# A change to a kernel

A Trainium2 kernel in raw Bass. Each change is traced through the code before it is run; then its result is given, and at the end why.

## The inputs

From the reference program:

~~~python
kernel_name = 'mk_seq_preln_d1_jaxref_r8_4fbdae'
_drawn_inputs = setup_inputs
def setup_inputs(seed: int=0):
    np.random.seed(seed)
    _w = jnp.asarray
    def _L0_attn_setup():
        import jax, jax.numpy as jnp
        import numpy as np
        DIM = 128
        NHEAD = 16
        HEAD_DIM = DIM // NHEAD
        def _rotate_half(t):
            h = t.shape[-1] // 2
            return jnp.concatenate([-t[..., h:], t[..., :h]], axis=-1)
        key = jax.random.key(seed)
        ks = jax.random.split(key, 5)
        B, N = (4, 256)
        return {'x': jax.random.normal(ks[0], (B, N, DIM), dtype=jnp.float32), 'qkv_w': jax.random.normal(ks[1], (3 * DIM, DIM), dtype=jnp.float32) * 0.02, 'qkv_b': jax.random.normal(ks[2], (3 * DIM,), dtype=jnp.float32) * 0.02, 'proj_w': jax.random.normal(ks[3], (DIM, DIM), dtype=jnp.float32) * 0.02, 'proj_b': jax.random.normal(ks[4], (DIM,), dtype=jnp.float32) * 0.02}
    _L0_attn_in = _L0_attn_setup()
    def _L0_ffn_setup():
        import jax, jax.numpy as jnp
        import numpy as np
        B, S, H, E = (2, 1024, 128, 8)
        SCALE = 0.5
        key = jax.random.key(seed)
        k1, k2 = jax.random.split(key)
        x = jax.random.normal(k1, (B, S, H), dtype=jnp.float32)
        gate_w = jax.random.normal(k2, (E, H), dtype=jnp.float32) * 0.02
        coeff = SCALE * (1.0 + 0.05 * jnp.arange(E, dtype=jnp.float32))
        expert_w = coeff[:, None, None] * jnp.eye(H, dtype=jnp.float32)
        return {'x': x, 'gate_w': gate_w, 'expert_w': expert_w}
    _L0_ffn_in = _L0_ffn_setup()
    _d = {'L0_attn_x': _L0_attn_in['x'], 'L0_attn_qkv_w': _L0_attn_in['qkv_w'], 'L0_attn_qkv_b': _L0_attn_in['qkv_b'], 'L0_attn_proj_w': _L0_attn_in['proj_w'], 'L0_attn_proj_b': _L0_attn_in['proj_b'], 'L0_ffn_gate_w': _L0_ffn_in['gate_w'], 'L0_ffn_expert_w': _L0_ffn_in['expert_w']}
    _x0 = _d['L0_attn_x']
    _d['L0_attn_x'] = jax.random.normal(jax.random.fold_in(jax.random.key(seed), 1), (4, 1024, 128), dtype=_x0.dtype)
    del _x0
    return _d
def setup_inputs(seed=0):
    import zlib
    import numpy as np
    out = dict(_drawn_inputs(seed))
    spreads = {}
    factors = {'L0_attn_qkv_w': 8.0, 'L0_attn_qkv_b': 8.0, 'L0_attn_proj_w': 8.0, 'L0_attn_proj_b': 2.721}
    for name, (base, spread) in spreads.items():
        noise = np.random.default_rng([zlib.crc32(name.encode()), seed]).standard_normal(out[name].shape)
        drawn = base * np.exp(spread * noise) if base else spread * noise
        out[name] = jnp.asarray(drawn.astype(out[name].dtype))
    for name, factor in factors.items():
        out[name] = (out[name] * factor).astype(out[name].dtype)
    return out
~~~

## The kernel

This version passes the check below. Parts that the changes do not touch are left out, as marked.

~~~python
import concourse.bass as bass
from concourse import mybir
from contextlib import ExitStack
P = 128
B, N, D = 4, 1024, 128
H, HD = 16, 8
E = 8
TILES = B * N // P
TPB = N // P
HALF = 512
UT = HALF // P
HEADS = B * H
SCALE = float(HD) ** -0.5
EPS = 1e-5
OR = HD + 1
CG = 32
Q_PARTS = [0, 1, 2, 0, 1, 0]
K_PARTS = [0, 0, 0, 1, 1, 2]
SPLITS = 3
SROWS = len(Q_PARTS) * HD
CROWS = SROWS + SPLITS
GROUPS_C = P // HD
HALF_R = HALF // GROUPS_C
BLOCK = N // GROUPS_C
QH = 4
QUADS = HEADS // QH
STEPS = 32
LAG_S = 8
LUMP = 4
S_OFF = STEPS + LAG_S
V_OFF = S_OFF + LUMP
T_DEN = V_OFF + STEPS + 3
T_MAX = STEPS + 1
SLOTS = 16
EV = E // 2
def layer_kernel(nc, x, qkv_w, qkv_b, proj_w, proj_b, gate_w, expert_w, ident_rot_c, cos_c, sin_c, rank_c, out, parts, heads_t, rden_t):
    f32, bf16 = mybir.dt.float32, mybir.dt.bfloat16
    ALU, ACT, AX = mybir.AluOpType, mybir.ActivationFunctionType, mybir.AxisListType
    ctx = ExitStack()
    with ctx:
        def sb(name, shape, dt=f32):
            return ctx.enter_context(nc.sbuf_tensor(name, shape, dt))
        def pb(name, shape, dt=f32):
            return ctx.enter_context(nc.psum_tensor(name, shape, dt))
        def sem(name):
            return ctx.enter_context(nc.semaphore(name))
# ... lines 47 to 72 left out
        xn = sb("xn", [P, 2, UT, D])
        xn_t = sb("xn_t", [P, 2, HALF])
        rc = sb("rc", [P, 2, 2, HALF])
        rope = sb("rope", [P, 2, HALF])
        res1 = sb("res1", [P, 2, HALF])
        split_sb = sb("split_sb", [P, 2, SPLITS, HALF], bf16)
        q_mx = sb("q_mx", [P, 4, N], bf16)
        k_mx = sb("k_mx", [P, 4, N], bf16)
        q_sc = sb("q_sc", [P, 4, N], bf16)
        k_sc = sb("k_sc", [P, 4, N], bf16)
        prob = sb("prob", [P, SLOTS, 2, HALF])
        v_ring = sb("v_ring", [P, 2, TPB, QH, CG])
        mx = sb("mx", [P, 2, QH, TPB, 2])
        mneg = sb("mneg", [P, 2, QH, TPB])
        mres = sb("mres", [P, 2, QH, TPB])
        zeros = sb("zeros", [P, QH, TPB])
# ... lines 89 to 91 left out
        den = sb("den", [QH * GROUPS_C, 2, BLOCK])
        rden = sb("rden", [QH * GROUPS_C, 2, BLOCK])
# ... lines 94 to 110 left out
        sel2 = prob[:, 6:8, :, :].rearrange("p g a (b c d) -> p g (a b) c d", c=2, d=D)
        ps_nat = [pb(f"ps_nat{i}", [P, HALF]) for i in range(2)]
        ps_s = [pb(f"ps_s{i}", [P, 2 * HALF]) for i in range(2)]
        ps_o = pb("ps_o", [P, HALF])
        ps_m = pb("ps_m", [P, HALF])
        ps_mt = ps_m[0:QH * SPLITS * TPB, 0:P // 2].bitcast(bf16)
        s_x0, s_x, s_const, s_wqkv, s_wtail, s_ones = sem("first_batch_loaded"), sem("x_loaded"), sem("consts_loaded"), sem("qkv_w_loaded"), sem("tail_w_loaded"), sem("ones_set")
        s_idbf, s_rows, s_eps = sem("ident_bf_made"), sem("tail_rows_loaded"), sem("eps_set")
        s_pgt_ps, s_pgt_sb, s_ewt_ps, s_ewt_sb = sem("pw_gw_t_in_psum"), sem("pw_gw_t_in_sbuf"), sem("ew_t_in_psum"), sem("ew_t_in_sbuf")
        s_wt_ps, s_wt_sb = sem("w_t_in_psum"), sem("w_t_in_sbuf")
        s_bn, s_mv, s_std, s_rstd = sem("bn_stats"), sem("mean_var"), sem("std"), sem("rstd")
        s_xn, s_xt_ps, s_xt_sb = sem("xn_made"), sem("xn_t_in_psum"), sem("xn_t_in_sbuf")
        s_qk_ps, s_v_ps, s_rc, s_v_sb = sem("qk_in_psum"), sem("v_in_psum"), sem("rotary_products"), sem("v_in_sbuf")
        s_rope, s_hi, s_res, s_mid, s_lo = sem("rope_made"), sem("high_part"), sem("first_residue"), sem("middle_part"), sem("low_part")
        s_parts = [sem("parts_stored_even"), sem("parts_stored_odd")]
        s_mstack = [sem("max_stack_even"), sem("max_stack_odd")]
        s_sstack = [sem("score_stack_even"), sem("score_stack_odd")]
        s_nat, s_mx, s_neg, s_mh, s_mr, s_mm, s_msp = sem("max_scores_in_psum"), sem("max_taken"), sem("max_negated"), sem("max_high"), sem("max_residue"), sem("max_middle"), sem("max_split")
        s_mt_ps, s_mt_sb = sem("max_rows_in_psum"), sem("max_rows_in_sbuf")
        s_mrow = [sem("max_rows_placed_even"), sem("max_rows_placed_odd")]
        s_sc, s_exp, s_pv, s_vr, s_o = sem("scores_in_psum"), sem("exp_done"), sem("lump_done"), sem("v_ring_filled"), sem("half_in_sbuf")
        s_den, s_rd, s_rdst = sem("den_loaded"), sem("den_inverted"), sem("rden_stored")
        s_xb, s_den_last, s_rdst_last = sem("x_biased"), sem("last_den_loaded"), sem("last_rden_stored")
        t_at = [sem("attn_staged_even"), sem("attn_staged_odd")]
        t_an, t_y_ps = sem("attn_normalised"), sem("proj_in_psum")
        t_x1, t_bn, t_mv, t_std, t_rstd, t_z = sem("x1_made"), sem("t_bn_stats"), sem("t_mean_var"), sem("t_std"), sem("t_rstd"), sem("z_made")
        t_zt_ps, t_zt_sb, t_g_ps = sem("z_t_in_psum"), sem("z_t_in_sbuf"), sem("gate_in_psum")
        t_hit, t_best, t_rnk, t_brnk, t_oh = sem("best_hit"), sem("best_score"), sem("ranked"), sem("best_rank"), sem("onehot_made")
        t_x1z, t_e_ps, t_selV, t_selA = sem("x1_plus_z"), sem("experts_in_psum"), sem("selected_by_vector"), sem("selected_by_scalar")
        t_s4, t_s2, t_s1, t_out = sem("summed_to_4"), sem("summed_to_2"), sem("summed_to_1"), sem("out_made")
        s_ost = [sem("first_half_stored"), sem("second_half_stored")]
        s_out = sem("out_stored")
        out_t = out.rearrange("b (t p) d -> p (b t) d", p=P)
        block = ctx.enter_context(nc.Block())
        def at(t, off, base, it):
            q, u = divmod(t - off, STEPS)
            if isinstance(base, int) and not 0 <= base + q < QUADS:
                return None, 0, 0, 0
            return base + q, q % 2, it + q // 2, u
        def turns(eng, turn, peel=1):
            turn(0, 0, 2 * peel * STEPS)
            with eng.Fori(peel, QUADS // 2) as it:
                turn(it * 2, it, 2 * STEPS)
            turn(QUADS, QUADS // 2, T_DEN + 1)
        def sums_at(rows, g):
            return rows.rearrange("c (j n) -> c j n", j=H)[:, bass.ds((g % (H // QH)) * QH, QH), bass.ds((g // (H // QH)) * BLOCK, BLOCK)]
        def need(eng, semaphore, count):
            if not isinstance(count, int) or count > 0:
                eng.wait_ge(semaphore, count)
        UNITS = TILES // UT
        STATS = [(0, TPB), (TPB, TILES)]
        def units(eng, unit, peel=0):
            for n in range(2 * peel):
                unit(n, n % 2, 2)
            with eng.Fori(peel, UNITS // 2 - 1) as it:
                for g in range(2):
                    unit(it * 2 + g, g, 2)
            unit(UNITS - 2, 0, 1)
            unit(UNITS - 1, 1, 0)
        @block.sync
        def _(sp):
            sp.dma_start(x_sb[:, 0:TPB, :], x[0].rearrange("(t p) d -> p t d", p=P)).then_inc(s_x0, 16)
            sp.dma_start(x_sb[:, TPB:TILES, :], x[1:B].rearrange("b (t p) d -> p (b t) d", p=P)).then_inc(s_x, 16)
            sp.dma_start(w_nat[:, :, :], qkv_w.rearrange("(c p) d -> p c d", p=P)).then_inc(s_wqkv, 16)
            sp.dma_start(b_cols[:, :], qkv_b[0:2 * D].rearrange("(c p) -> p c", p=P), allow_slow_non_contiguous=True).then_inc(s_wqkv, 16)
            sp.dma_start(ident_rot[:, :, :], ident_rot_c).then_inc(s_wqkv, 16)
            sp.dma_start(pw_nat[:, :], proj_w).then_inc(s_wtail, 16)
            sp.dma_start(gw_nat[:, :], gate_w).then_inc(s_wtail, 16)
            sp.dma_start(ew_nat[:, :, :], expert_w.rearrange("e f h -> f e h")).then_inc(s_wtail, 16)
            sp.dma_start(cos_t[:, :], cos_c).then_inc(s_const, 16)
            sp.dma_start(sin_t[:, :], sin_c).then_inc(s_const, 16)
            sp.dma_start(vb_row[:, :], qkv_b[2 * D:3 * D].rearrange("(a d) -> a d", a=1).broadcast_to((P, D))).then_inc(s_const, 16)
            sp.dma_start(pb_row[:, :], proj_b.rearrange("(a d) -> a d", a=1).broadcast_to((P, D))).then_inc(s_rows, 16)
            sp.dma_start(rank[:, :, :], rank_c).then_inc(s_rows, 16)
            def park(f):
                for s in range(SPLITS):
                    for qk in range(2):
                        if s == 0:
                            sp.wait_ge(s_hi, f * 2 + qk + 1)
                        elif s == 1:
                            sp.wait_ge(s_mid, f * 2 + qk + 1)
                        else:
                            sp.wait_ge(s_lo, f * 2 + qk + 1)
                        sp.dma_start(parts[qk, :, s, :, bass.ds(f * HALF, HALF)], split_sb[:, qk, s, :]).then_inc(s_parts[qk], 16)
            def parked(units_done):
                for qk in range(2):
                    sp.wait_ge(s_parts[qk], 16 * SPLITS * (units_done + 1))
            def load_stacks(g, par, q_to, k_to, signal):
                for j in range(QH):
                    h = (g % (H // QH)) * QH + j
                    row, pair = 64 * (j % 2), par * 2 + j // 2
                    for s in range(SPLITS):
                        k = SPLITS - s
                        rows = slice(row + K_PARTS.index(s) * HD, row + (K_PARTS.index(s) + k) * HD)
                        col = bass.ds((g // (H // QH)) * N, N)
                        sp.dma_start(q_to[rows, pair, :], parts[0, bass.ds(h, 1), 0:k, :, col].rearrange("a s d n -> (a s d) n")).then_inc(signal, 16)
                        sp.dma_start(k_to[rows, pair, :], parts[1, bass.ds(h, 1), s, :, col].broadcast_to((k, HD, N))).then_inc(signal, 16)
            def store_half(g, half, k):
                sp.wait_ge(s_o, g * 2 + half + 1)
                for j in range(QH):
                    tok = ((g % (H // QH)) * QH + j) * (N // QH) + (g // (H // QH)) * BLOCK
                    sp.dma_start(heads_t[half * 8:(half + 1) * 8, :, bass.ds(tok, BLOCK)].rearrange("c o r -> o c r"),
                                 o_sb[j * CG:j * CG + OR, half, :].rearrange("o (c r) -> o c r", r=BLOCK)).then_inc(s_ost[half], 16)
            def feed(g, par, k, last=False):
                if not last:
                    need(sp, s_nat, g * STEPS * 2)
                    load_stacks(g + 1, 1 - par, q_mx, k_mx, s_mstack[1 - par])
                need(sp, s_sc, (g - 1) * STEPS)
                load_stacks(g, par, q_sc, k_sc, s_sstack[par])
                if not isinstance(g, int) or g > 0:
                    store_half(g - 1, 0, k)
                sp.wait_ge(s_mt_sb, g + 1)
                for j in range(QH):
                    row = 64 * (j % 2) + SROWS
                    for s in range(SPLITS):
                        src = (j * SPLITS + s) * TPB
                        sp.dma_start(q_sc[row + s:row + s + 1, par * 2 + j // 2, :].rearrange("a (t q) -> a t q", q=P),
                                     ms_t[src:src + TPB, par, :]).then_inc(s_mrow[par], 16)
                if not isinstance(g, int) or g > 0:
                    store_half(g - 1, 1, k)
            for f in range(2):
                park(f)
            parked(2)
            load_stacks(0, 0, q_mx, k_mx, s_mstack[0])
            with sp.Fori(2, UNITS) as f:
                park(f)
            sp.wait_ge(s_ones, 1)
            parked(UNITS)
            for g in range(2):
                feed(g, g, 0)
            with sp.Fori(1, QUADS // 2 - 1) as it:
                for g in range(2):
                    feed(it * 2 + g, g, it)
            for g in range(QUADS - 2, QUADS):
                feed(g, g % 2, 0, g == QUADS - 1)
            for half in range(2):
                store_half(QUADS - 1, half, 0)
            def stage(n, g):
                tok = bass.ds(n * HALF, HALF)
                sp.dma_start(a_raw[:, g, :], heads_t[:, 0:HD, tok]).then_inc(t_at[g], 16)
                sp.dma_start(a_rden[:, g, :], rden_t[:, tok].rearrange("c (a n) -> c a n", a=1).broadcast_to((GROUPS_C, HD, HALF))).then_inc(t_at[g], 16)
            sp.wait_ge(s_rdst, 16 * (QUADS - 1))
            for n in range(2):
                stage(n, n)
            for half in range(2):
                sp.wait_ge(s_ost[half], 16 * QH * QUADS)
            sp.dma_start(den[:, 1, :], sums_at(heads_t[:, HD, :], QUADS - 1)).then_inc(s_den_last, 16)
            sp.wait_ge(s_rd, QUADS)
            sp.dma_start(sums_at(rden_t, QUADS - 1), rden[:, 1, :]).then_inc(s_rdst_last, 16)
            sp.wait_ge(s_rdst_last, 16)
            def store(n, g, ahead):
                if ahead == 2:
                    sp.wait_ge(t_an, n + 1)
                    stage(n + 2, g)
                sp.wait_ge(t_out, n + 1)
                sp.dma_start(out_t[:, bass.ds(n * UT, UT), :], y_all[:, bass.ds(n * UT, UT), :]).then_inc(s_out, 16)
            units(sp, store)
            sp.wait_ge(s_out, 16 * UNITS)
        @block.gpsimd
        def _(pool):
            nc.gpsimd.memset(eps_c[:, :], EPS).then_inc(s_eps, 1)
            for qk in range(2):
                nc.gpsimd.memset(credit[:, qk:qk + 1], 0.0).then_inc(s_parts[qk], 16 * SPLITS)
            nc.gpsimd.memset(credit[:, 4:5], 0.0).then_inc(s_rope, 2)
            nc.gpsimd.memset(zeros[:, :, :], 0.0)
            nc.gpsimd.memset(v_ring[:, :, :, :, :], 1.0)
            nc.gpsimd.memset(k_sc[:, :, :], 1.0).then_inc(s_ones, 1)
            pool.wait_ge(s_wqkv, 48)
            nc.gpsimd.tensor_copy(ident_bf[:, :], ident).then_inc(s_idbf, 1)
            def residues(f, g, ahead):
                for qk in range(2):
                    pool.wait_ge(s_rc, f * 2 + qk + 1 + 2)
                    nc.gpsimd.tensor_tensor(rope[:, qk, :], rc[:, qk, 0, :], rc[:, qk, 1, :], ALU.add).then_inc(s_rope, 1)
                for qk in range(2):
                    pool.wait_ge(s_hi, f * 2 + qk + 1)
                    nc.gpsimd.tensor_tensor(res1[:, qk, :], rope[:, qk, :], split_sb[:, qk, 0, :], ALU.subtract).then_inc(s_res, 1)
                for qk in range(2):
                    pool.wait_ge(s_mid, f * 2 + qk + 1)
                    nc.gpsimd.tensor_tensor(split_sb[:, qk, 2, :], res1[:, qk, :], split_sb[:, qk, 1, :], ALU.subtract).then_inc(s_lo, 1)
            units(pool, residues)
            pool.wait_ge(s_v_sb, UNITS + 1)
            def values(g, p):
                need(pool, s_pv, (g - 1) * (STEPS // LUMP))
                nc.gpsimd.tensor_copy(v_ring[:, p, :, :, 0:HD], v_all[:, bass.ds((g // (H // QH)) * TPB, TPB), bass.ds((g % (H // QH)) * QH * HD, QH * HD)]
                                      .rearrange("p t (j d) -> p t j d", d=HD)).then_inc(s_vr, 1)
            def split_max(g, p):
                pool.wait_ge(s_neg, g + 1)
                need(pool, s_mt_ps, g - 1)
                nc.gpsimd.tensor_tensor(msp[:, p, :, 0, :], mneg[:, p, :, :], zeros[:, :, :], ALU.subtract).then_inc(s_mh, 1)
                pool.wait_ge(s_mh, g + 1)
                nc.gpsimd.tensor_tensor(mres[:, p, :, :], mneg[:, p, :, :], msp[:, p, :, 0, :], ALU.subtract).then_inc(s_mr, 1)
                pool.wait_ge(s_mr, g + 1)
                nc.gpsimd.tensor_tensor(msp[:, p, :, 1, :], mres[:, p, :, :], zeros[:, :, :], ALU.subtract).then_inc(s_mm, 1)
                pool.wait_ge(s_mm, g + 1)
                nc.gpsimd.tensor_tensor(msp[:, p, :, 2, :], mres[:, p, :, :], msp[:, p, :, 1, :], ALU.subtract).then_inc(s_msp, 1)
            def sums(g, p):
                for half in range(2):
                    pool.wait_ge(s_ost[half], 16 * QH * (g + 1))
                pool.dma_start(den[:, p, :], sums_at(heads_t[:, HD, :], g)).then_inc(s_den, 16)
                pool.wait_ge(s_rd, g + 1)
                pool.dma_start(sums_at(rden_t, g), rden[:, p, :]).then_inc(s_rdst, 16)
            def quad(g, p):
                values(g, p)
                split_max(g, p)
                if not isinstance(g, int) or g > 0:
                    sums(g - 1, 1 - p)
            quad(0, 0)
            pool.wait_ge(s_rows, 32)
            pool.wait_ge(s_xn, UNITS)
            nc.gpsimd.tensor_tensor(x_sb[:, :, :], x_sb[:, :, :], pb_row[:, :].rearrange("p (a d) -> p a d", a=1).broadcast_to((P, TILES, D)), ALU.add).then_inc(s_xb, 1)
            quad(1, 1)
            with pool.Fori(1, QUADS // 2) as it:
                for p in range(2):
                    quad(it * 2 + p, p)
            def normalise(n, g):
                pool.wait_ge(t_at[g], 32 * ((n - g) // 2 + 1))
                nc.gpsimd.tensor_tensor(a_t[:, g, :], a_raw[:, g, :], a_rden[:, g, :], ALU.mult).then_inc(t_an, 1)
            def combine(n, g, ahead):
                pool.wait_ge(t_z, n + 1)
                need(pool, t_out, n - 1)
                nc.gpsimd.tensor_tensor(x1z[:, g, :, :], x1[:, g, :, :], z[:, g, :, :], ALU.add).then_inc(t_x1z, 1)
                for t in range(UT):
                    c = n * UT + t + 1
                    pool.wait_ge(t_selV, c)
                    pool.wait_ge(t_selA, c)
                    nc.gpsimd.tensor_tensor(sel[:, t % 2, 0:4, :], sel[:, t % 2, 0:4, :], sel[:, t % 2, 4:8, :], ALU.add).then_inc(t_s4, 1)
                    pool.wait_ge(t_s4, c)
                    nc.gpsimd.tensor_tensor(sel2[:, g, t, :, :], sel[:, t % 2, 0:2, :], sel[:, t % 2, 2:4, :], ALU.add).then_inc(t_s2, 1)
                    if t == 0 and ahead == 2:
                        normalise(n + 2, g)
# ... lines 341 to 344 left out
        def _(act):
            act.wait_ge(s_ewt_ps, 1)
            nc.scalar.activation(ew_t[:, :, :].rearrange("p e d -> p (e d)"), ps_s[0][:, :], ACT.Copy).then_inc(s_ewt_sb, 1)
            act.wait_ge(s_eps, 1)
            for c, (first, end) in enumerate(STATS):
                act.wait_ge(s_mv, end)
                nc.scalar.activation(std[:, first:end], mv[:, first:end, 1], ACT.Sqrt, bias=eps_c[:, :]).then_inc(s_std, 1)
            def xt_copy(f, g):
                act.wait_ge(s_xt_ps, f + 1)
                nc.scalar.activation(xn_t[:, g, :], ps_m[:, :], ACT.Copy).then_inc(s_xt_sb, 1)
            def high_middle(f, g, ahead):
                for qk in range(2):
                    act.wait_ge(s_rope, f * 2 + qk + 1 + 2)
                    act.wait_ge(s_parts[qk], 16 * SPLITS * (f + 1))
                    nc.scalar.activation(split_sb[:, qk, 0, :], rope[:, qk, :], ACT.Copy).then_inc(s_hi, 1)
                if ahead:
                    xt_copy(f + 1, 1 - g)
                for qk in range(2):
                    act.wait_ge(s_res, f * 2 + qk + 1)
                    nc.scalar.activation(split_sb[:, qk, 1, :], res1[:, qk, :], ACT.Copy).then_inc(s_mid, 1)
            xt_copy(0, 0)
            units(act, high_middle)
            def turn(base, it, steps):
                for t in range(steps):
                    g, par, k, u = at(t, S_OFF, base, it)
                    if g is not None:
                        if u % LUMP == 0:
                            need(act, s_pv, g * (STEPS // LUMP) + u // LUMP - SLOTS // LUMP + 1)
                        act.wait_ge(s_sc, g * STEPS + u + 1)
                        nc.scalar.activation(prob[:, u % SLOTS, :, :].rearrange("p a q -> p (a q)"), ps_s[u % 2][:, :], ACT.Exp, scale=SCALE).then_inc(s_exp, 1)
                    g, par, k, u = at(t, T_MAX, base, it)
                    if g is not None and u == 0:
                        act.wait_ge(s_mt_ps, g + 1)
                        need(act, s_mrow[par], 16 * SPLITS * QH * k)
                        nc.scalar.activation(ms_t[:, par, :], ps_mt, ACT.Copy).then_inc(s_mt_sb, 1)
                    g, par, k, u = at(t, V_OFF + 1, base, it)
                    if g is not None and u % (STEPS // 2) == STEPS // 2 - LUMP:
                        half = u // (STEPS // 2)
                        act.wait_ge(s_pv, (g * 2 + half + 1) * (STEPS // 2 // LUMP))
                        need(act, s_ost[half], 16 * QH * g)
                        nc.scalar.activation(o_sb[:, half, :], ps_o[:, :], ACT.Copy).then_inc(s_o, 1)
            turns(act, turn)
            def root(n, g):
                act.wait_ge(t_mv, n * UT + UT)
                nc.scalar.activation(stdt[:, g, :], mvt[:, g, :, 1], ACT.Sqrt, bias=eps_c[:, :]).then_inc(t_std, 1)
            def z_copy(n, g):
                act.wait_ge(t_zt_ps, n + 1)
                nc.scalar.activation(z_t[:, g, :], ps_m[:, :], ACT.Copy).then_inc(t_zt_sb, 1)
            def select(n, g, t):
                act.wait_ge(t_e_ps, n * UT + t + 1)
                act.wait_ge(t_oh, n + 1)
                need(act, t_s2, n * UT + t - 1)
                for e in range(EV, E):
                    ins = nc.scalar.activation(sel[:, t % 2, e, :], ps_s[t % 2][:, e * D:(e + 1) * D], ACT.Copy, scale=onehot[:, g, t, e:e + 1])
                ins.then_inc(t_selA, 1)
            def tail_unit(n, g, ahead):
                select(n, g, 0)
                select(n, g, 1)
                if ahead:
                    root(n + 1, 1 - g)
                select(n, g, 2)
                if ahead:
                    z_copy(n + 1, 1 - g)
                select(n, g, 3)
            root(0, 0)
            z_copy(0, 0)
            units(act, tail_unit, 1)
        @block.vector
        def _(dve):
            nc.vector.memset(credit[:, 2:3], 0.0).then_inc(s_rc, 2)
            nc.vector.memset(credit[:, 3:4], 0.0).then_inc(s_v_sb, 1)
            dve.wait_ge(s_wt_ps, 1)
            nc.vector.tensor_copy(w_t[:, 0:4, :].rearrange("p c d -> p (c d)"), ps_nat[0][:, :])
            nc.vector.tensor_copy(w_t[:, 4, :], ps_nat[1][:, 0:P])
            nc.vector.tensor_copy(b_qk[:, :, :].rearrange("p a b -> p (a b)"), ps_nat[1][:, P:P + 4]).then_inc(s_wt_sb, 1)
            dve.wait_ge(s_pgt_ps, 1)
            nc.vector.tensor_copy(pw_t[:, :], ps_nat[1][:, 2 * P:3 * P])
            nc.vector.tensor_copy(gw_t[:, :], ps_nat[1][:, 3 * P:3 * P + E]).then_inc(s_pgt_sb, 1)
            for c, (first, end) in enumerate(STATS):
                dve.wait_ge((s_x0, s_x)[c], 16)
                with dve.Fori(first // UT, end // UT) as it:
                    for t in range(UT):
                        nc.vector.bn_stats(bn6[:, bass.ds(it * UT + t, 1), :].rearrange("p a s -> p (a s)"), x_sb[:, bass.ds(it * UT + t, 1), :].rearrange("p a d -> p (a d)")).then_inc(s_bn, 1)
                dve.wait_ge(s_bn, end)
                for t in range(first, end):
# ... lines 430 to 433 left out
            dve.wait_ge(s_rstd, 2)
            dve.wait_ge(s_const, 48)
            def normalise(f, g):
                for t in range(UT):
                    c = f * UT + t
                    ins = nc.vector.tensor_scalar(xn[:, g, t, :], x_sb[:, bass.ds(c, 1), :].rearrange("p a d -> p (a d)"),
                                                  mv[:, bass.ds(c, 1), 0:1].rearrange("p a s -> p (a s)"), rstd[:, bass.ds(c, 1)], ALU.subtract, ALU.mult)
                ins.then_inc(s_xn, 1)
            def rotate(f, g, ahead):
                if ahead:
                    normalise(f + 1, 1 - g)
                for qk in range(2):
# ... lines 446 to 448 left out
                    for a, table in ((0, cos_t), (1, sin_t)):
# ... lines 450 to 453 left out
                        ins = nc.vector.scalar_tensor_tensor(to, src, b_qk[:, a, qk:qk + 1], tab, ALU.add, ALU.mult)
                    ins.then_inc(s_rc, 1)
                dve.wait_ge(s_v_ps, f + 1)
                nc.vector.tensor_tensor(v_all[:, bass.ds(f * UT, UT), :], ps_o[:, :].rearrange("p (t d) -> p t d", t=UT),
                                        vb_row[:, :].rearrange("p (a d) -> p a d", a=1).broadcast_to((P, UT, D)), ALU.add).then_inc(s_v_sb, 1)
            normalise(0, 0)
            units(dve, rotate)
            def invert(g, par):
                if isinstance(g, int) and g == QUADS - 1:
                    dve.wait_ge(s_den_last, 16)
                else:
                    dve.wait_ge(s_den, 16 * (g + 1))
                need(dve, s_rdst, 16 * (g - 1))
                nc.vector.reciprocal(rden[:, par, :], den[:, par, :]).then_inc(s_rd, 1)
            def turn(base, it, steps):
                for t in range(steps):
                    g, par, k, u = at(t, 0, base, it)
                    if g is not None:
                        if u == 0:
                            need(dve, s_neg, g - 1)
                        pair, half, tile = u % 2, u // 2 % 2, u // 4
                        for j in range(2):
                            dve.wait_ge(s_nat, (g * STEPS + u) * 2 + j + 1)
                            nc.vector.tensor_reduce(mx[:, par, pair * 2 + j, tile, half:half + 1], ps_nat[j][:, :], AX.X, ALU.max).then_inc(s_mx, 1)
                        if u == STEPS - 1:
                            dve.wait_ge(s_mx, (g + 1) * STEPS * 2)
                            need(dve, s_msp, g - 1)
                            nc.vector.tensor_reduce(mneg[:, par, :, :], mx[:, par, :, :, :], AX.X, ALU.max, negate=True).then_inc(s_neg, 1)
                    g, par, k, u = at(t, T_DEN, base, it)
                    if g is not None and u == 0 and not (isinstance(g, int) and g == QUADS - 1):
                        invert(g, par)
            turns(dve, turn, 2)
            def residual(n, g):
                dve.wait_ge(t_y_ps, n + 1)
                nc.vector.tensor_tensor(x1[:, g, :, :], ps_o[:, :].rearrange("p (t d) -> p t d", t=UT), x_sb[:, bass.ds(n * UT, UT), :], ALU.add).then_inc(t_x1, 1)
                dve.wait_ge(t_x1, n + 1)
                for t in range(UT):
                    nc.vector.bn_stats(bn6t[:, g, t, :], x1[:, g, t, :]).then_inc(t_bn, 1)
                dve.wait_ge(t_bn, n * UT + UT)
                nc.vector.memset(credit[:, 5:6], 0.0)
                for t in range(UT):
                    nc.vector.bn_aggr(mvt[:, g, t, :], bn6t[:, g, t, :]).then_inc(t_mv, 1)
            def second_norm(n, g):
                dve.wait_ge(t_std, n + 1)
                nc.vector.reciprocal(rstdt[:, g, :], stdt[:, g, :]).then_inc(t_rstd, 1)
                dve.wait_ge(t_rstd, n + 1)
                for t in range(UT):
                    ins = nc.vector.tensor_scalar(z[:, g, t, :], x1[:, g, t, :], mvt[:, g, t, 0:1], rstdt[:, g, t:t + 1], ALU.subtract, ALU.mult)
                ins.then_inc(t_z, 1)
# ... lines 503 to 515 left out
            def select(n, g, t):
                dve.wait_ge(t_e_ps, n * UT + t + 1)
                dve.wait_ge(t_oh, n + 1)
                need(dve, t_s2, n * UT + t - 1)
                nc.vector.tensor_tensor(sel[:, t % 2, 0:EV, :], ps_s[t % 2][:, 0:EV * D].rearrange("p (e d) -> p e d", d=D),
                                        onehot[:, g, t, 0:EV].rearrange("p (e a) -> p e a", a=1).broadcast_to((P, EV, D)), ALU.mult).then_inc(t_selV, 1)
            def finish(n, g):
                dve.wait_ge(t_s2, n * UT + UT)
                nc.vector.tensor_tensor(sel2[:, g, :, 0, :], sel2[:, g, :, 0, :], sel2[:, g, :, 1, :], ALU.add).then_inc(t_s1, 1)
                dve.wait_ge(t_s1, n + 1)
                dve.wait_ge(t_x1z, n + 1)
                nc.vector.tensor_tensor(y_all[:, bass.ds(n * UT, UT), :], sel2[:, g, :, 0, :], x1z[:, g, :, :], ALU.add).then_inc(t_out, 1)
# ... lines 528 to 549 left out
        def _(pe):
# ... lines 551 to 566 left out
            def tokens_t(f, g):
                pe.wait_ge(s_xn, f + 1)
                for t in range(UT):
                    ins = nc.tensor.transpose(ps_m[:, t * P:(t + 1) * P], xn[:, g, t, :], ident)
                ins.then_inc(s_xt_ps, 1)
            def project(f, g, ahead):
                pe.wait_ge(s_xt_sb, f + 1)
                for qk in range(2):
                    pe.wait_ge(s_rc, f * 2 + qk + 1)
                    for a in range(2):
                        ins = mm(ps_s[qk][:, a * HALF:(a + 1) * HALF], w_t[:, 2 * qk + a, :], xn_t[:, g, :], start=True, stop=True)
                    ins.then_inc(s_qk_ps, 1)
                    if ahead and qk == 0:
                        tokens_t(f + 1, 1 - g)
                pe.wait_ge(s_v_sb, f + 1)
                for t in range(UT):
                    ins = mm(ps_o[:, t * P:(t + 1) * P], xn_t[:, g, t * P:(t + 1) * P], w_t[:, 4, :], start=True, stop=True)
                ins.then_inc(s_v_ps, 1)
            tokens_t(0, 0)
            pe.wait_ge(s_ewt_sb, 1)
# ... lines 587 to 592 left out
            def turn(base, it, steps):
                for t in range(steps):
                    g, par, k, u = at(t, 0, base, it)
                    if g is not None:
                        pair, half, tile = u % 2, u // 2 % 2, u // 4
                        if u == 0:
                            pe.wait_ge(s_mstack[par], 16 * 2 * SPLITS * QH * (k + 1))
                        for j in range(2):
                            need(pe, s_mx, (g * STEPS + u) * 2 + j - 1)
                            rows = slice(64 * j, 64 * j + SROWS)
                            mm(ps_nat[j][:, :], q_mx[rows, par * 2 + pair, tile * P:(tile + 1) * P], k_mx[rows, par * 2 + pair, half * HALF:(half + 1) * HALF],
                               start=True, stop=True).then_inc(s_nat, 1)
                    g, par, k, u = at(t, S_OFF, base, it)
                    if g is not None:
                        pair, tile, half = u % 2, u // 2 % TPB, u // (2 * TPB)
                        if u == 0:
                            pe.wait_ge(s_sstack[par], 16 * 2 * SPLITS * QH * (k + 1))
                            pe.wait_ge(s_mrow[par], 16 * SPLITS * QH * (k + 1))
                        need(pe, s_exp, g * STEPS + u - 1)
                        for j in range(2):
                            rows = slice(64 * j, 64 * j + CROWS)
                            ins = mm(ps_s[u % 2][:, j * HALF:(j + 1) * HALF], k_sc[rows, par * 2 + pair, tile * P:(tile + 1) * P],
                                     q_by_c[rows, par * 2 + pair, half * 8:(half + 1) * 8, :, :], start=True, stop=True)
                        ins.then_inc(s_sc, 1)
                    g, par, k, u = at(t, V_OFF, base, it)
                    if g is not None and u % LUMP == 0:
                        half = u // (STEPS // 2)
                        if u == 0:
                            pe.wait_ge(s_vr, g + 1)
                        if u % (STEPS // 2) == 0:
                            need(pe, s_o, g * 2 + half)
                        pe.wait_ge(s_exp, g * STEPS + u + LUMP)
                        for tile in (u // 2 % TPB, u // 2 % TPB + 1):
                            for j in range(QH):
                                ins = mm(ps_o[j * CG:(j + 1) * CG, :], v_ring[:, par, tile, j, :], prob[:, tile * 2 + j // 2, j % 2, :],
                                         start=tile == 0, stop=tile == TPB - 1)
                        ins.then_inc(s_pv, 1)
                    g, par, k, u = at(t, T_MAX, base, it)
                    if g is not None and u == 0:
                        pe.wait_ge(s_msp, g + 1)
                        need(pe, s_mt_sb, g)
                        nc.tensor.transpose(ps_mt, msp[:, par, :, :, :].rearrange("p j s t -> p (j s t)"), ident_bf[:, :]).then_inc(s_mt_ps, 1)
            turns(pe, turn)
            def attn_proj(n, g):
                pe.wait_ge(t_an, n + 1)
                for t in range(UT):
                    ins = mm(ps_o[:, t * P:(t + 1) * P], a_t[:, g, t * P:(t + 1) * P], pw_t[:, :], start=True, stop=True)
                ins.then_inc(t_y_ps, 1)
            def gates(n, g):
                pe.wait_ge(t_z, n + 1)
                for t in range(UT):
                    ins = nc.tensor.transpose(ps_m[:, t * P:(t + 1) * P], z[:, g, t, :], ident)
                ins.then_inc(t_zt_ps, 1)
                pe.wait_ge(t_zt_sb, n + 1)
                for t in range(UT):
                    ins = mm(ps_m[:, t * E:(t + 1) * E], z_t[:, g, t * P:(t + 1) * P], gw_t[:, :], start=True, stop=True)
                ins.then_inc(t_g_ps, 1)
            def experts(n, g, t):
                need(pe, t_selV, n * UT + t - 1)
                need(pe, t_selA, n * UT + t - 1)
                for half in range(2):
                    ins = mm(ps_s[t % 2][:, half * HALF:(half + 1) * HALF], z_t[:, g, t * P:(t + 1) * P],
                             ew_t[:, half * 4:(half + 1) * 4, :].rearrange("p e d -> p (e d)"), start=True, stop=True)
                ins.then_inc(t_e_ps, 1)
            def tail_unit(n, g, ahead):
                experts(n, g, 0)
                if ahead:
                    attn_proj(n + 1, 1 - g)
                experts(n, g, 1)
                experts(n, g, 2)
                if ahead:
                    gates(n + 1, 1 - g)
                experts(n, g, 3)
            attn_proj(0, 0)
            gates(0, 0)
            units(pe, tail_unit, 1)
_INS = ["L0_attn_x", "L0_attn_qkv_w", "L0_attn_qkv_b", "L0_attn_proj_w", "L0_attn_proj_b", "L0_ffn_gate_w", "L0_ffn_expert_w"]
def _constants():
    import numpy as np
    f = np.arange(P)
    id_rot = np.zeros((P, 2, P), np.float32)
    id_rot[f, 0, f] = 1.0
    low = f % HD < HD // 2
    id_rot[np.where(low, f + HD // 2, f - HD // 2), 1, f] = np.where(low, -1.0, 1.0)
    inv_freq = (np.float32(1.0) / np.float32(10000.0) ** (np.arange(0, HD, 2, dtype=np.float32) / np.float32(HD))).astype(np.float32)
    angle = np.arange(N, dtype=np.float32)[None, :] * inv_freq[f % (HD // 2)][:, None]
    rank = np.tile(np.arange(E, 0, -1, dtype=np.float32), (P, UT, 1))
    return {"ident_rot": id_rot, "cos": np.cos(angle, dtype=np.float32), "sin": np.sin(angle, dtype=np.float32), "rank": rank}
def kernel(**inputs):
# ... lines 682 to 691 left out
    for name, a in arrays.items():
        args.append(nc.dram_tensor(name, a.shape, _mybir.dt.float32, kind="ExternalInput").ap())
    out = nc.dram_tensor("out_0", (B, N, D), _mybir.dt.float32, kind="ExternalOutput").ap()
    parts = nc.dram_tensor("parts", (2, H, SPLITS, HD, B * N), _mybir.dt.bfloat16).ap()
    heads_t = nc.dram_tensor("heads_t", (GROUPS_C, OR, B * N), _mybir.dt.float32).ap()
    rden_t = nc.dram_tensor("rden_t", (GROUPS_C, B * N), _mybir.dt.float32).ap()
# ... lines 698 to 701 left out
~~~

## The check

Each version is built for the chip and then run in the instruction-level simulator with its race detector on. The run must end, and the outputs must be finite and agree with the reference within bounds. A version can fail by a data race, a semaphore race, a deadlock, NaN or inf, wrong values, a read of memory that it has not written, or a refusal by the build. The simulator fills memory that was never written with NaN and refuses most reads of bytes that still belong to an earlier tile.

## Change 1, to the kernel above

~~~diff
--- before.py
+++ after.py
@@ -25,13 +25,13 @@
 QH = 4
 QUADS = HEADS // QH
 STEPS = 32
-LAG_S = 8
+LAG_S = 12
 LUMP = 4
 S_OFF = STEPS + LAG_S
 V_OFF = S_OFF + LUMP
-T_DEN = V_OFF + STEPS + 3
+T_DEN = V_OFF + STEPS + 8
 T_MAX = STEPS + 1
-SLOTS = 16
+SLOTS = 8
 EV = E // 2
 def layer_kernel(nc, x, qkv_w, qkv_b, proj_w, proj_b, gate_w, expert_w, ident_rot_c, cos_c, sin_c, rank_c, out, parts, heads_t, rden_t):
     f32, bf16 = mybir.dt.float32, mybir.dt.bfloat16
@@ -76,10 +76,10 @@
         rope = sb("rope", [P, 2, HALF])
         res1 = sb("res1", [P, 2, HALF])
         split_sb = sb("split_sb", [P, 2, SPLITS, HALF], bf16)
-        q_mx = sb("q_mx", [P, 4, N], bf16)
+        q_mx = sb("q_mx", [P, 2 * QH, N], bf16)
         k_mx = sb("k_mx", [P, 4, N], bf16)
         q_sc = sb("q_sc", [P, 4, N], bf16)
-        k_sc = sb("k_sc", [P, 4, N], bf16)
+        k_sc = sb("k_sc", [P, 2 * QH, N], bf16)
         prob = sb("prob", [P, SLOTS, 2, HALF])
         v_ring = sb("v_ring", [P, 2, TPB, QH, CG])
         mx = sb("mx", [P, 2, QH, TPB, 2])
@@ -114,7 +114,7 @@
         ps_o = pb("ps_o", [P, HALF])
         ps_m = pb("ps_m", [P, HALF])
         ps_mt = ps_m[0:QH * SPLITS * TPB, 0:P // 2].bitcast(bf16)
-        s_x0, s_x, s_const, s_wqkv, s_wtail, s_ones = sem("first_batch_loaded"), sem("x_loaded"), sem("consts_loaded"), sem("qkv_w_loaded"), sem("tail_w_loaded"), sem("ones_set")
+        s_x0, s_x, s_const, s_wqkv, s_wtail, s_ones, s_zeros = sem("first_batch_loaded"), sem("x_loaded"), sem("consts_loaded"), sem("qkv_w_loaded"), sem("tail_w_loaded"), sem("ones_set"), sem("zeros_set")
         s_idbf, s_rows, s_eps = sem("ident_bf_made"), sem("tail_rows_loaded"), sem("eps_set")
         s_pgt_ps, s_pgt_sb, s_ewt_ps, s_ewt_sb = sem("pw_gw_t_in_psum"), sem("pw_gw_t_in_sbuf"), sem("ew_t_in_psum"), sem("ew_t_in_sbuf")
         s_wt_ps, s_wt_sb = sem("w_t_in_psum"), sem("w_t_in_sbuf")
@@ -130,7 +130,7 @@
         s_mrow = [sem("max_rows_placed_even"), sem("max_rows_placed_odd")]
         s_sc, s_exp, s_pv, s_vr, s_o = sem("scores_in_psum"), sem("exp_done"), sem("lump_done"), sem("v_ring_filled"), sem("half_in_sbuf")
         s_den, s_rd, s_rdst = sem("den_loaded"), sem("den_inverted"), sem("rden_stored")
-        s_xb, s_den_last, s_rdst_last = sem("x_biased"), sem("last_den_loaded"), sem("last_rden_stored")
+        s_xb = sem("x_biased")
         t_at = [sem("attn_staged_even"), sem("attn_staged_odd")]
         t_an, t_y_ps = sem("attn_normalised"), sem("proj_in_psum")
         t_x1, t_bn, t_mv, t_std, t_rstd, t_z = sem("x1_made"), sem("t_bn_stats"), sem("t_mean_var"), sem("t_std"), sem("t_rstd"), sem("z_made")
@@ -195,30 +195,40 @@
             def parked(units_done):
                 for qk in range(2):
                     sp.wait_ge(s_parts[qk], 16 * SPLITS * (units_done + 1))
-            def load_stacks(g, par, q_to, k_to, signal):
+            def load_stacks(g, par, q_to, k_to, stationary, signal):
                 for j in range(QH):
                     h = (g % (H // QH)) * QH + j
-                    row, pair = 64 * (j % 2), par * 2 + j // 2
+                    row = 64 * (j % 2)
+                    q_at, k_at = [par * QH + j if to is stationary else par * 2 + j // 2 for to in (q_to, k_to)]
                     for s in range(SPLITS):
                         k = SPLITS - s
                         rows = slice(row + K_PARTS.index(s) * HD, row + (K_PARTS.index(s) + k) * HD)
                         col = bass.ds((g // (H // QH)) * N, N)
-                        sp.dma_start(q_to[rows, pair, :], parts[0, bass.ds(h, 1), 0:k, :, col].rearrange("a s d n -> (a s d) n")).then_inc(signal, 16)
-                        sp.dma_start(k_to[rows, pair, :], parts[1, bass.ds(h, 1), s, :, col].broadcast_to((k, HD, N))).then_inc(signal, 16)
-            def store_half(g, half, k):
+                        sp.dma_start(q_to[rows, q_at, :], parts[0, bass.ds(h, 1), 0:k, :, col].rearrange("a s d n -> (a s d) n")).then_inc(signal, 16)
+                        sp.dma_start(k_to[rows, k_at, :], parts[1, bass.ds(h, 1), s, :, col].broadcast_to((k, HD, N))).then_inc(signal, 16)
+            def store_half(g, half):
+                tok = [((g % (H // QH)) * QH + j) * (N // QH) + (g // (H // QH)) * BLOCK for j in range(QH)]
                 sp.wait_ge(s_o, g * 2 + half + 1)
                 for j in range(QH):
-                    tok = ((g % (H // QH)) * QH + j) * (N // QH) + (g // (H // QH)) * BLOCK
-                    sp.dma_start(heads_t[half * 8:(half + 1) * 8, :, bass.ds(tok, BLOCK)].rearrange("c o r -> o c r"),
+                    sp.dma_start(heads_t[half * 8:(half + 1) * 8, :, bass.ds(tok[j], BLOCK)].rearrange("c o r -> o c r"),
                                  o_sb[j * CG:j * CG + OR, half, :].rearrange("o (c r) -> o c r", r=BLOCK)).then_inc(s_ost[half], 16)
-            def feed(g, par, k, last=False):
+            def load_sums(g, par):
+                sums = sums_at(heads_t[:, HD, :], g)
+                for half in range(2):
+                    sp.wait_ge(s_ost[half], 16 * QH * (g + 1))
+                sp.dma_start(den[:, par, :], sums).then_inc(s_den, 16)
+            def store_inverted(g, par):
+                sp.dma_start(sums_at(rden_t, g), rden[:, par, :]).then_inc(s_rdst, 16)
+            def feed(g, par, last=False):
                 if not last:
                     need(sp, s_nat, g * STEPS * 2)
-                    load_stacks(g + 1, 1 - par, q_mx, k_mx, s_mstack[1 - par])
+                    load_stacks(g + 1, 1 - par, q_mx, k_mx, q_mx, s_mstack[1 - par])
                 need(sp, s_sc, (g - 1) * STEPS)
-                load_stacks(g, par, q_sc, k_sc, s_sstack[par])
-                if not isinstance(g, int) or g > 0:
-                    store_half(g - 1, 0, k)
+                load_stacks(g, par, q_sc, k_sc, k_sc, s_sstack[par])
+                if not isinstance(g, int) or g > 1:
+                    store_half(g - 2, 1)
+                    load_sums(g - 2, par)
+                    sp.wait_ge(s_rd, g - 1)
                 sp.wait_ge(s_mt_sb, g + 1)
                 for j in range(QH):
                     row = 64 * (j % 2) + SROWS
@@ -226,25 +236,31 @@
                         src = (j * SPLITS + s) * TPB
                         sp.dma_start(q_sc[row + s:row + s + 1, par * 2 + j // 2, :].rearrange("a (t q) -> a t q", q=P),
                                      ms_t[src:src + TPB, par, :]).then_inc(s_mrow[par], 16)
+                if not isinstance(g, int) or g > 1:
+                    store_inverted(g - 2, par)
                 if not isinstance(g, int) or g > 0:
-                    store_half(g - 1, 1, k)
+                    store_half(g - 1, 0)
             for f in range(2):
                 park(f)
             parked(2)
-            load_stacks(0, 0, q_mx, k_mx, s_mstack[0])
+            sp.wait_ge(s_zeros, 1)
+            load_stacks(0, 0, q_mx, k_mx, q_mx, s_mstack[0])
             with sp.Fori(2, UNITS) as f:
                 park(f)
+            sp.wait_ge(s_zeros, 2)
             sp.wait_ge(s_ones, 1)
             parked(UNITS)
             for g in range(2):
-                feed(g, g, 0)
+                feed(g, g)
             with sp.Fori(1, QUADS // 2 - 1) as it:
                 for g in range(2):
-                    feed(it * 2 + g, g, it)
+                    feed(it * 2 + g, g)
             for g in range(QUADS - 2, QUADS):
-                feed(g, g % 2, 0, g == QUADS - 1)
-            for half in range(2):
-                store_half(QUADS - 1, half, 0)
+                feed(g, g % 2, g == QUADS - 1)
+            store_half(QUADS - 2, 1)
+            load_sums(QUADS - 2, 0)
+            sp.wait_ge(s_rd, QUADS - 1)
+            store_inverted(QUADS - 2, 0)
             def stage(n, g):
                 tok = bass.ds(n * HALF, HALF)
                 sp.dma_start(a_raw[:, g, :], heads_t[:, 0:HD, tok]).then_inc(t_at[g], 16)
@@ -253,11 +269,11 @@
             for n in range(2):
                 stage(n, n)
             for half in range(2):
-                sp.wait_ge(s_ost[half], 16 * QH * QUADS)
-            sp.dma_start(den[:, 1, :], sums_at(heads_t[:, HD, :], QUADS - 1)).then_inc(s_den_last, 16)
+                store_half(QUADS - 1, half)
+            load_sums(QUADS - 1, 1)
             sp.wait_ge(s_rd, QUADS)
-            sp.dma_start(sums_at(rden_t, QUADS - 1), rden[:, 1, :]).then_inc(s_rdst_last, 16)
-            sp.wait_ge(s_rdst_last, 16)
+            store_inverted(QUADS - 1, 1)
+            sp.wait_ge(s_rdst, 16 * QUADS)
             def store(n, g, ahead):
                 if ahead == 2:
                     sp.wait_ge(t_an, n + 1)
@@ -274,7 +290,9 @@
             nc.gpsimd.memset(credit[:, 4:5], 0.0).then_inc(s_rope, 2)
             nc.gpsimd.memset(zeros[:, :, :], 0.0)
             nc.gpsimd.memset(v_ring[:, :, :, :, :], 1.0)
-            nc.gpsimd.memset(k_sc[:, :, :], 1.0).then_inc(s_ones, 1)
+            nc.gpsimd.memset(q_mx[:, :, :], 0.0)
+            nc.gpsimd.memset(k_mx[:, :, :], 0.0).then_inc(s_zeros, 1)
+            nc.gpsimd.memset(q_sc[:, :, :], 0.0).then_inc(s_zeros, 1)
             pool.wait_ge(s_wqkv, 48)
             nc.gpsimd.tensor_copy(ident_bf[:, :], ident).then_inc(s_idbf, 1)
             def residues(f, g, ahead):
@@ -303,17 +321,9 @@
                 nc.gpsimd.tensor_tensor(msp[:, p, :, 1, :], mres[:, p, :, :], zeros[:, :, :], ALU.subtract).then_inc(s_mm, 1)
                 pool.wait_ge(s_mm, g + 1)
                 nc.gpsimd.tensor_tensor(msp[:, p, :, 2, :], mres[:, p, :, :], msp[:, p, :, 1, :], ALU.subtract).then_inc(s_msp, 1)
-            def sums(g, p):
-                for half in range(2):
-                    pool.wait_ge(s_ost[half], 16 * QH * (g + 1))
-                pool.dma_start(den[:, p, :], sums_at(heads_t[:, HD, :], g)).then_inc(s_den, 16)
-                pool.wait_ge(s_rd, g + 1)
-                pool.dma_start(sums_at(rden_t, g), rden[:, p, :]).then_inc(s_rdst, 16)
             def quad(g, p):
                 values(g, p)
                 split_max(g, p)
-                if not isinstance(g, int) or g > 0:
-                    sums(g - 1, 1 - p)
             quad(0, 0)
             pool.wait_ge(s_rows, 32)
             pool.wait_ge(s_xn, UNITS)
@@ -413,6 +423,11 @@
         def _(dve):
             nc.vector.memset(credit[:, 2:3], 0.0).then_inc(s_rc, 2)
             nc.vector.memset(credit[:, 3:4], 0.0).then_inc(s_v_sb, 1)
+            for j in range(2):
+                mine, other = [k_sc[64 * (i % 2):64 * (i % 2) + 64, :, :].rearrange("p (a j) n -> p a j n", j=2)[:, :, j, :] for i in (j, j + 1)]
+                nc.vector.memset(other, 0.0)
+                ins = nc.vector.memset(mine, 1.0)
+            ins.then_inc(s_ones, 1)
             dve.wait_ge(s_wt_ps, 1)
             nc.vector.tensor_copy(w_t[:, 0:4, :].rearrange("p c d -> p (c d)"), ps_nat[0][:, :])
             nc.vector.tensor_copy(w_t[:, 4, :], ps_nat[1][:, 0:P])
@@ -459,10 +474,7 @@
             normalise(0, 0)
             units(dve, rotate)
             def invert(g, par):
-                if isinstance(g, int) and g == QUADS - 1:
-                    dve.wait_ge(s_den_last, 16)
-                else:
-                    dve.wait_ge(s_den, 16 * (g + 1))
+                dve.wait_ge(s_den, 16 * (g + 1))
                 need(dve, s_rdst, 16 * (g - 1))
                 nc.vector.reciprocal(rden[:, par, :], den[:, par, :]).then_inc(s_rd, 1)
             def turn(base, it, steps):
@@ -599,8 +611,7 @@
                             pe.wait_ge(s_mstack[par], 16 * 2 * SPLITS * QH * (k + 1))
                         for j in range(2):
                             need(pe, s_mx, (g * STEPS + u) * 2 + j - 1)
-                            rows = slice(64 * j, 64 * j + SROWS)
-                            mm(ps_nat[j][:, :], q_mx[rows, par * 2 + pair, tile * P:(tile + 1) * P], k_mx[rows, par * 2 + pair, half * HALF:(half + 1) * HALF],
+                            mm(ps_nat[j][:, :], q_mx[:, par * QH + pair * 2 + j, tile * P:(tile + 1) * P], k_mx[:, par * 2 + pair, half * HALF:(half + 1) * HALF],
                                start=True, stop=True).then_inc(s_nat, 1)
                     g, par, k, u = at(t, S_OFF, base, it)
                     if g is not None:
@@ -610,9 +621,8 @@
                             pe.wait_ge(s_mrow[par], 16 * SPLITS * QH * (k + 1))
                         need(pe, s_exp, g * STEPS + u - 1)
                         for j in range(2):
-                            rows = slice(64 * j, 64 * j + CROWS)
-                            ins = mm(ps_s[u % 2][:, j * HALF:(j + 1) * HALF], k_sc[rows, par * 2 + pair, tile * P:(tile + 1) * P],
-                                     q_by_c[rows, par * 2 + pair, half * 8:(half + 1) * 8, :, :], start=True, stop=True)
+                            ins = mm(ps_s[u % 2][:, j * HALF:(j + 1) * HALF], k_sc[:, par * QH + pair * 2 + j, tile * P:(tile + 1) * P],
+                                     q_by_c[:, par * 2 + pair, half * 8:(half + 1) * 8, :, :], start=True, stop=True)
                         ins.then_inc(s_sc, 1)
                     g, par, k, u = at(t, V_OFF, base, it)
                     if g is not None and u % LUMP == 0:
@@ -622,9 +632,10 @@
                         if u % (STEPS // 2) == 0:
                             need(pe, s_o, g * 2 + half)
                         pe.wait_ge(s_exp, g * STEPS + u + LUMP)
-                        for tile in (u // 2 % TPB, u // 2 % TPB + 1):
+                        for n in range(0, LUMP, 2):
+                            tile, slot = (u + n) // 2 % TPB, (u + n) % SLOTS
                             for j in range(QH):
-                                ins = mm(ps_o[j * CG:(j + 1) * CG, :], v_ring[:, par, tile, j, :], prob[:, tile * 2 + j // 2, j % 2, :],
+                                ins = mm(ps_o[j * CG:(j + 1) * CG, :], v_ring[:, par, tile, j, :], prob[:, slot + j // 2, j % 2, :],
                                          start=tile == 0, stop=tile == TPB - 1)
                         ins.then_inc(s_pv, 1)
                     g, par, k, u = at(t, T_MAX, base, it)
@@ -663,6 +674,7 @@
                 if ahead:
                     gates(n + 1, 1 - g)
                 experts(n, g, 3)
+            pe.wait_ge(s_o, 2 * QUADS)
             attn_proj(0, 0)
             gates(0, 0)
             units(pe, tail_unit, 1)
~~~

### Trace

1. Hunks in order.
 - Constants: `LAG_S` 12, so S_OFF 44, V_OFF 48, T_DEN 88; `SLOTS` 8.
 - `q_mx` and `k_sc` become [P, 8, N] bf16; `s_zeros` is new; `s_den_last` and `s_rdst_last` go.
 - SP: `load_stacks` gains `stationary`; `load_sums` and `store_inverted` are new; `feed` is reordered; the last quad's stores follow two `stage` calls.
 - Pool: zero memsets of `q_mx`, `k_mx`, `q_sc`; `sums` is removed. DVE: four memsets of `k_sc`; simpler `invert`.
 - PE: full 128-row max and score matmuls, new `slot` arithmetic, and a wait on `s_o` before `attn_proj(0, 0)`.

2. Space. `prob` drops from 64 to 32 KiB per partition. `q_mx` and `k_sc` each go from 8 to 16 KiB. The net is 16 KiB less, so nothing tightens. `sel2 = prob[:, 6:8, ...]` still lies inside 8 slots. Lines 94 to 110 are left out, so other views into `prob`, `q_mx` or `k_sc` cannot be checked.

3. Does the smaller ring overwrite live probabilities? Exp u writes slot u % 8 and at lump L = u // 4 waits for `s_pv` >= 8g + L - 2 + 1. For u=8, g=0 that is 1: lump 0, which read slots 0 to 3, is done. For u=12 it is 2, slots 4 to 7. For g=1, u=0 it is 7: lump 6 (u=24..27, slots 0 to 3) is done. For u=4 it is 8. Every reuse is covered.

4. Does the lump read the right slots? At u=4: n=0 gives tile 2, slot 4; n=2 gives tile 3, slot 6. Exps 4 and 5 wrote tile 2 for pairs 0 and 1; `slot + j // 2` and `j % 2` pick them. At u=28: tiles 6 and 7, slots 4 and 6. At u=16 tile is 0, so `start` opens the second half. PE waits for exp g*32+u+4 first. The values match.

5. Can PE and ACT block each other on 8 slots? Lump 0 issues at t=48 after score 4 and needs exps 0 to 3. Score 8 issues at t=52 and needs 7 exps, while exp 8 needs lump 0. At g=1, exp 4 needs all lumps of g=0, the last of which is at t=76; score 4 of g=1 is at t=80. No cycle.

6. Rows outside the data in the max matmul. `q_mx[:, par*QH+pair*2+j, :]` has 48 data rows at 64*(j%2). All other rows hold the Pool zero, because no load touches them: `q_at` is par*QH+j for `q_mx`. `k_mx` is zeroed, then loaded at par*2+j//2 in both halves, so its other half is finite and is multiplied by zero. The first load waits for `s_zeros` >= 1, which is attached to the `k_mx` memset after the `q_mx` one. Each Q7 core takes its share in order and the completion joins all eight, as the Trainium skill's GPSIMD page says, so both memsets have landed.

7. The score matmul. DVE loop j=0: `other` is partitions 64..127 at even heads, 0; `mine` is 0..63 at even heads, 1. j=1: `other` (i=2) is 0..63 at odd heads, 0; `mine` is 64..127 at odd heads, 1. All bytes are covered. Rows 48..50 of each head stay 1 to carry the max rows; rows 51..63 are 1 but meet `q_sc` zeros. The other half's score and max rows meet `k_sc` zeros. SP waits for `s_zeros` 2 and `s_ones` 1 before any `q_sc` or `k_sc` load. The sum is unchanged and no NaN enters.

8. Parity reuse of the stacks. `k_sc` par*4+j is reloaded after `s_sc` >= (g-1)*32, all scores of g-2; `q_mx` for g+1 after `s_nat` >= 64g, all maxima of g-1. `to is stationary` compares the same handles. Both orders hold.

9. Could DVE's `invert` and the new SP order deadlock? Times relative to quad g's first step: DVE inverts g-2 at 88-64 = 24. It needs `load_sums(g-2)` in `feed(g)`, after `s_nat` 64g (step -1), `s_sc` 32(g-1) (step 11) and `s_o` for (g-2, 1) at 77-64 = 13. All lie before 24. `feed(g-1)` ends after `s_mt_sb` g at step 1 and `s_o` (g-2, 0) at -3. Then `feed(g)` waits for `s_mt_sb` g+1 at 33, and the scores need `s_mrow` at 44. First case: feed(2) needs ACT step 77, and invert(0) is at 88. This closes.

10. ACT's reuse of `o_sb`: copy (g, 1) at step 77 needs `store_half(g-1, 1)` in `feed(g+1)`, reachable after its `s_sc` 32g at step 43 and `s_o` at 45. Copy (g, 0) at 61 needs `store_half(g-1, 0)` at the end of `feed(g)`, after 33. PE needs copy (g, 0) at 64. No cycle.

11. Loop indices with T_DEN = 88. In DVE's peeled 128 steps, quads 0 and 1 invert at t=88 and 120. In the loop, base=4: t=24 gives g=2, t=56 gives g=3. In the tail, base=16: t=24 gives 14; 15 is skipped. Each `s_rd` count occurs once. The call for quad 15 is in left-out lines; its new wait, `s_den` 256, is met by `load_sums(QUADS - 1, 1)`.

12. `den`, `rden` and their semaphores. `load_sums(g)` follows `s_rd` for g-1, so only one den load is outstanding and `den[par]` has been read. `invert(g)` waits for `s_rdst` 16(g-1) although store g-1 has been issued too. Is that wait ambiguous? The Trainium skill's DMA page denies FIFO completion per issuing engine, but says that an increment lands only after every earlier write from its SDMA engine. The former Pool chain had the same alternation of den loads and stores with the same threshold; the change moves it to SP with a later den load of the same queue between, as before. The change adds no new kind of overlap, though a residual doubt stays.

13. The earlier `stage(0)` and `stage(1)`. They read columns 0..1023, heads 0 to 3. Quad 15 writes (12+j)*256+192, disjoint. Quads up to 14 are stored: `load_sums(14)` waited for both `s_ost`, and `s_rdst` 240 is waited. Later stages follow `s_rdst` 256. Formerly staging implied that all of `ps_o` was evacuated; the new `pe.wait_ge(s_o, 2 * QUADS)` restores that. If `a_raw`, `a_rden` or `a_t` were views of `prob`, the early writes would race with quad 15's lumps; those lines are left out.

14. Removed Pool `sums`: `values` and `split_max` keep their own waits on `s_pv`, `s_neg` and `s_mt_ps`. `v_ring` and `zeros` are used only by Pool before their own semaphores, so moving `s_ones` costs nothing.

15. Weighing: no printed line gives a failure. The riskiest new access is the full-height matmul over rows once unwritten, closed by `s_zeros`, `s_ones` and the zero halves. Next is early staging, closed for DRAM and `ps_o` but not for hidden aliases. A pass is forecast, with a data race on staged buffers as the main alternative.

Verdict before the run: it passes the check (chance of passing: 77 in 100).

### Result

The version passed the check.

## Why change 1 passed

A near version failed with a data race:

~~~text
RaceCondition: Serialization hazard (Pool instruction with Q7 core 4 writing SBUF partitions 64-79 then Pool instruction with Q7 core 0 writing SBUF partitions 64-79): the earlier instruction is Pool instruction #13 and engine Pool is only synchronized with Pool instructions through #4 when the current instruction issues; two Q7 cores both reading, or both writing, the same 16 SBUF partitions at the same time can corrupt data and hang the Pool engine (seen on trn2 hardware). Make the Pool engine wait for the earlier instruction's completion before it issues the current one.
Earlier instruction:
I-1129 :  PL Memset out=[dt.bfloat16@q_sc_set:[[4096, 128], [1, 4096]]] mode=Const constant=0 
[cut]
~~~

From that version to this one (the hunks that bear on the fault; 2 others are left out):

~~~diff
--- before.py
+++ after.py
@@ -291,11 +292,6 @@
             nc.gpsimd.memset(v_ring[:, :, :, :, :], 1.0)
             nc.gpsimd.memset(q_mx[:, :, :], 0.0)
-            nc.gpsimd.memset(k_mx[:, :, :], 0.0).then_inc(s_ones, 1)
-            nc.gpsimd.memset(q_sc[:, :, :], 0.0)
-            for j in range(2):
-                mine, other = [k_sc[64 * (i % 2):64 * (i % 2) + 64, :, :].rearrange("p (a j) n -> p a j n", j=2)[:, :, j, :] for i in (j, j + 1)]
-                nc.gpsimd.memset(other, 0.0)
-                ins = nc.gpsimd.memset(mine, 1.0)
-            ins.then_inc(s_ones, 1)
+            nc.gpsimd.memset(k_mx[:, :, :], 0.0).then_inc(s_zeros, 1)
+            nc.gpsimd.memset(q_sc[:, :, :], 0.0).then_inc(s_zeros, 1)
             pool.wait_ge(s_wqkv, 48)
             nc.gpsimd.tensor_copy(ident_bf[:, :], ident).then_inc(s_idbf, 1)
@@ -428,4 +424,9 @@
             nc.vector.memset(credit[:, 2:3], 0.0).then_inc(s_rc, 2)
             nc.vector.memset(credit[:, 3:4], 0.0).then_inc(s_v_sb, 1)
+            for j in range(2):
+                mine, other = [k_sc[64 * (i % 2):64 * (i % 2) + 64, :, :].rearrange("p (a j) n -> p a j n", j=2)[:, :, j, :] for i in (j, j + 1)]
+                nc.vector.memset(other, 0.0)
+                ins = nc.vector.memset(mine, 1.0)
+            ins.then_inc(s_ones, 1)
             dve.wait_ge(s_wt_ps, 1)
             nc.vector.tensor_copy(w_t[:, 0:4, :].rearrange("p c d -> p (c d)"), ps_nat[0][:, :])
~~~

The place that could most easily break is the setting of `k_sc`, whose unused 64-row halves must be 0 and whose max rows must meet 1. It takes four memsets, two of them on operands that start at partition 64. In this version they run on DVE and end in `ins.then_inc(s_ones, 1)`; SP waits for `s_ones` 1 and `s_zeros` 2 before `feed` loads `k_sc` and `q_sc`.

In the near version the same four memsets stood on Pool, directly after `nc.gpsimd.memset(q_sc[:, :, :], 0.0)`, with no Pool wait. The message names that `q_sc` memset with core 4 writing partitions 64-79, then a Pool instruction with core 0 writing partitions 64-79. The later instruction is cut from the message; it is likely the first `memset(other, 0.0)`, since for j=0 `other` starts at partition 64 and cores are counted from the operand's start.

The rule comes from the message: two Q7 cores may not both write the same 16 partitions at one time, so Pool must wait for the earlier instruction. It applies even though the two buffers differ. The Pool memsets left all start at partition 0 across 128 partitions, so each core stays on its own partitions. `s_zeros` separates Pool's increments from DVE's `s_ones`.

On a chip. No chip run of this version is shown, and a pass in the simulator leaves that open.

The trace in hindsight. Step 7 carries the value argument and step 6 the zeroed rows, but neither treats the engine as the risk. Step 1 lists "DVE: four memsets of `k_sc`" without asking what Pool would have done with a start at partition 64, so the core overlap is never tested; the forecast rests on values and waits.

Step 12's comparison holds for quads 0 to 14: the old chain issued its den loads and `rden` stores from Pool in the same alternation and with the same threshold. Its "as before" is inexact only for quad 15, which the old code served from SP with separate `s_den_last` and `s_rdst_last`. The pass settles its doubt for the checker only.

Step 11 rested on left-out lines for quad 15's `invert`, step 13 for aliases of the staged buffers, step 2 for other views.

To carry over. When memsets or copies on part of the partitions are added to Pool, compare each operand's start partition with that of the Pool instructions not yet waited for, even when the buffers differ, since cores count from the operand's start.
